# A change to a kernel

A Trainium2 kernel in raw Bass. Each change is traced through the code before it is run; then its result is given, and at the end why.

## The inputs

From the reference program:

~~~python
kernel_name = 'mk_adaln_d2_jaxref_r8_0af8b9'
~~~

The reference program's inputs, by name, type and shape:

~~~text
L0_attn_x: float32 [4, 1024, 128]
L0_attn_qkv_w: float32 [128, 384]
L0_attn_qkv_b: float32 [384]
L0_attn_out_w: float32 [128, 128]
L0_attn_out_b: float32 [128]
L0_attn_proj: float32 [16, 8, 64]
L0_ffn_Wr: float32 [128, 64]
L0_ffn_br: float32 [64]
L0_ffn_Wup: float32 [64, 128, 32]
L0_ffn_bup: float32 [64, 32]
L0_ffn_Wgate: float32 [64, 128, 32]
L0_ffn_bgate: float32 [64, 32]
L0_ffn_Wdown: float32 [64, 32, 128]
L0_ffn_bdown: float32 [64, 128]
L0_c: float32 [4, 128]
L0_wmod: float32 [128, 768]
L1_attn_W_qkv: float32 [384, 128]
L1_attn_W_out: float32 [128, 128]
L1_attn_b_out: float32 [128]
L1_ffn_w_gate: float32 [352, 128]
L1_ffn_w_up: float32 [352, 128]
L1_ffn_w_down: float32 [128, 352]
L1_c: float32 [4, 128]
L1_wmod: float32 [128, 768]
~~~

## The kernel

This version passes the check below. Parts that the changes do not touch are left out, as marked.

~~~python
from contextlib import ExitStack
import concourse.bass as bass
from concourse import mybir
F32 = mybir.dt.float32
F16 = mybir.dt.float16
BF16 = mybir.dt.bfloat16
U32 = mybir.dt.uint32
ALU = mybir.AluOpType
ACT = mybir.ActivationFunctionType
AX = mybir.AxisListType
ds = bass.ds
P = 128
NB = 4
L = 1024
T = NB * L
ST = 512
NC = L // P
WS = 64.0
NH, HD, MF = 16, 8, 64
E, HH = 64, 32
GS, NG = 64, T // 64
# ... lines 22 to 25 left out
FIRST = 1
# ... lines 27 to 29 left out
class Chain:
    def __init__(self, eng, sem, turn=None, per=0, first=0):
        self.eng, self.sem, self.turn, self.per, self.n, self.first = eng, sem, turn, per, 0, first
    def __call__(self, ins):
        self.n += 1
        ins.then_inc(self.sem, 1)
        base = 0 if self.turn is None else self.turn * self.per
        self.eng.wait_ge(self.sem, base + self.first + self.n)
    def end(self):
        assert self.turn is None or self.n == self.per, self.n
# ... lines 40 to 43 left out
def fp4_quant(nc, step, src, dst, n, w):
# ... lines 45 to 48 left out
    xn, m = w["xn"][:, 0:n], w["m"][:, 0:n]
# ... lines 50 to 53 left out
    step(nc.vector.tensor_tensor(blocks(xn), blocks(src), bc(rc), ALU.mult))
    step(nc.vector.tensor_scalar(m.bitcast(U32), xn.bitcast(U32), 0x7F800000, None, ALU.bitwise_and))
    step(nc.vector.tensor_scalar(m, m, 1.0, 1.5 * 2.0 ** 22, ALU.max, ALU.mult))
    step(nc.vector.tensor_tensor(xn, xn, m, ALU.add))
    step(nc.vector.tensor_tensor(xn, xn, m, ALU.subtract))
    return nc.vector.tensor_tensor(blocks(dst), blocks(xn), bc(sc), ALU.mult)
FP4_STEPS = 9
def program(nc, x, qkv_w, qkv_b, out_w, out_b, proj, Wr, br, Wup, bup, Wgate, bgate, Wdown, bdown,
            c0, wmod0, W_qkv1, W_out1, b_out1, w_gate, w_up, w_down, c1, wmod1, out):
    x_t = x.rearrange("b (s p) d -> (b s) p d", p=P)
    out_t = out.rearrange("b (s p) d -> (b s) p d", p=P)
    ctx = ExitStack()
    with ctx:
        def sb(name, shape, dt=F32):
            return ctx.enter_context(nc.sbuf_tensor(name, shape, dt))
        def scoped(stage):
            taken = []
            def stand(dma=()):
                for h in taken:
                    nc.sync.sem_inc(h, 16 if h in dma else FIRST)
                nc.all_engine_barrier()
            def clear():
                nums = sorted(h.num for h in taken)
                runs = [n for n in nums if n - 1 not in nums]
                for first in runs:
                    last = next(n for n in nums if n >= first and n + 1 not in nums)
                    nc.gpsimd.sem_clear(range(first, last + 1))
                nc.all_engine_barrier()
            def sem(name):
                taken.append(stage.enter_context(nc.semaphore(name)))
                return taken[-1]
            stage.callback(clear)
            return sem, stand
        bank = [ctx.enter_context(nc.psum_tensor(f"bank{i}", [P, ST], F32)) for i in range(8)]
        XT = sb("XT", [P, T])
# ... lines 89 to 94 stand in the diff
        gb_tile = sb("gb_tile", [P, NB, L // ST])
        Wf = [[sb(f"Wf{i}{j}", [P, NH * MF], F16) for j in "hl"] for i in "qk"]
        Wv = [sb(f"Wv{j}", [P, P], F16) for j in "hl"]
        bf = sb("bf", [P, 8, 2])
        bv = sb("bv", [P, P])
        Wo0 = sb("Wo0", [P, P])
        causal = sb("causal", [P, 4, P])
# ... lines 102 to 107 stand in the diff
        Wd = sb("Wd", [P, EBLK, P])
        bu, bg = sb("bu", [P, EBLK]), sb("bg", [P, EBLK])
        bd = [sb(f"bd{j}", [P, P], F16) for j in "hl"]
        spread = sb("spread", [P, EBLK, P], F16)
        ones16 = sb("ones16", [P, P], F16)
        ones32 = sb("ones32", [P, P])
        W1 = [sb(f"W1{j}", [P, 3 * P], F16) for j in "hl"]
        Wo1 = sb("Wo1", [P, P])
        wgT, wuT = sb("wgT", [P, I_FF]), sb("wuT", [P, I_FF])
        wdT = sb("wdT", [P, 3, P])
        with ExitStack() as tmp:
            sem, _ = scoped(tmp)
            def tb(name, shape, dt=F32):
                return tmp.enter_context(nc.sbuf_tensor(name, shape, dt))
            w0 = tb("w0", [P, 3 * P])
            wqkT = tb("wqkT", [P, 2 * P])
            projbd = tb("projbd", [P, NH * MF])
            bqk = tb("bqk", [P, 2])
            cT = tb("cT", [P, 2, NB])
            wm = tb("wm", [P, 2, 6 * P])
            bo = tb("bo", [P, 2])
            sgn, mag = tb("sgn", [P, 2, NB]), tb("mag", [P, 2, NB])
            wr_f, bd_f = tb("wr_f", [P, E]), tb("bd_f", [P, P])
            wu_f, wg_f = tb("wu_f", [P, E * HH]), tb("wg_f", [P, E * HH])
            w1_f, wo1_f = tb("w1_f", [P, 3, P]), tb("wo1_f", [P, P])
            wq_n, wq_q = tb("wq_n", [P, QW]), tb("wq_q", [P, QW])
            work = {k: tb("prep_" + k, [P, QW]) for k in ("xn", "m")}
            work |= {k: tb("prep_" + k, [P, QW // 16]) for k in ("sc", "rc")}
            xin = tb("xin", [P, 8, 4, P])
            s_zero = sem("prep_zero")
            s_const = sem("prep_const")
            s_load = sem("prep_load")
            s_ew = sem("prep_ew")
# ... lines 141 to 151 left out
            N_CONST = 11
            with nc.allow_non_contiguous_dma("small transposed weights"), nc.Block() as block:
                @block.gpsimd
                def _(pool):
                    step = Chain(pool, s_const)
# ... lines 157 to 159 left out
                    step(nc.gpsimd.memset(ident[:], 1.0))
                    step(nc.gpsimd.affine_select(out=ident[:], in_=ident[:], compare_op=ALU.is_equal, fill=0.0,
# ... lines 162 to 165 left out
                    step(nc.gpsimd.memset(mean_w[:], 1.0 / P))
# ... lines 167 to 174 left out
                    assert step.n == N_CONST
                @block.sync
                def _(sp):
                    def load(which, s, dst, src):
                        sp.dma_start(dst, src).then_inc(s, 16)
# ... lines 180 to 213 left out
                def _(act):
# ... lines 215 to 218 left out
                    for i in range(8):
                        act.wait_ge(s_xt[i % 2], i // 2 + 1)
                        nc.scalar.copy(XT[:, i * ST:(i + 1) * ST], bank[i % 2][:, :]).then_inc(s_xtd[i % 2], 1)
                @block.tensor
                def _(pe):
                    pe.wait_ge(s_const, 2)
                    for i in range(8):
                        pe.wait_ge(s_x[i], 16)
                        pe.wait_ge(s_xtd[i % 2], i // 2)
                        for c in range(4):
                            t = nc.tensor.transpose(bank[i % 2][:, c * P:(c + 1) * P], xin[:, i, c, :], ident[:])
                        t.then_inc(s_xt[i % 2], 1)
                    pe.wait_ge(s_silu, 1)
                    for l in range(2):
                        for j in range(6):
                            n = (l * 6 + j) * NB
                            m = nc.tensor.matmul(bank[2][:, n:n + NB], wm[:, l, j * P:(j + 1) * P], cT[:, l, :],
                                                 start=True, stop=True)
                    m.then_inc(s_mod, 1)
                    for i in range(2):
                        t = nc.tensor.transpose(bank[3][:, i * P:(i + 1) * P], w0[:, i * P:(i + 1) * P], ident[:])
                    t.then_inc(s_wqt, 1)
                    pe.wait_ge(s_wqtd, 1)
                    for i in range(2):
                        for k in range(2):
                            nc.tensor.matmul(bank[4 + 2 * i + k][:, :], wqkT[:, i * P:(i + 1) * P],
                                             projbd[:, k * ST:(k + 1) * ST], start=True, stop=True).then_inc(s_wf, 1)
                    for p in range(8):
                        m = nc.tensor.matmul(bank[3][:, 2 * p:2 * p + 2], projbd[:, p * P:(p + 1) * P], bqk[:, :],
                                             start=True, stop=True)
                    m.then_inc(s_wf, 1)
                    pe.wait_ge(s_l1, n_load[2])
                    pe.wait_ge(s_wfd, 1)
                    for i in range(3):
                        nc.tensor.transpose(bank[4][:, i * P:(i + 1) * P], w1_f[:, i, :], ident[:])
                    nc.tensor.transpose(bank[4][:, 3 * P:4 * P], wo1_f[:], ident[:]).then_inc(s_tr, 1)
                    pe.wait_ge(s_q4, 1)
                    for k, n in enumerate(NBLK):
                        for i in range(2):
                            nc.tensor.transpose(bank[5 + i][:, k * P:k * P + n],
                                                wq_q[0:n, (3 * i + k) * P:(3 * i + k + 1) * P], ident[0:n, 0:n])
                        t = nc.tensor.transpose(bank[7][0:n, k * P:(k + 1) * P],
                                                wq_q[:, 6 * P + k * P:6 * P + k * P + n], ident[:])
                    t.then_inc(s_tr, 1)
# ... lines 263 to 268 stand in the diff
                        step(nc.vector.tensor_scalar(mod[:, :, j, :], mod[:, :, j, :], 1.0, None, ALU.add))
                    for j in (2, 5):
                        step(nc.vector.tensor_scalar(sgn[:], mod[:, :, j, :], 0.0, 2.0, ALU.is_ge, ALU.mult))
                        step(nc.vector.scalar_tensor_tensor(mag[:], mod[:, :, j, :], -1.0, mod[:, :, j, :], ALU.mult, ALU.max))
                        step(nc.vector.tensor_scalar(mag[:], mag[:], 0.25, None, ALU.max))
                        step(nc.vector.scalar_tensor_tensor(mod[:, :, j, :], sgn[:], 1.0, mag[:], ALU.subtract, ALU.mult))
                    for l in range(2):
                        step(nc.vector.tensor_scalar(ga_bo[:, l, :], mod[:, l, 2, :], bo[:, l:l + 1], None, ALU.mult))
                    step(nc.vector.tensor_copy(gb_tile[:], mod[:, 1, 5, :].unsqueeze(2).to_broadcast([P, NB, L // ST])))
                    dve.wait_ge(s_wqt, 1)
                    nc.vector.tensor_copy(wqkT[:], bank[3][:, 0:2 * P]).then_inc(s_wqtd, 1)
                    dve.wait_ge(s_wf, 5)
                    for i in range(2):
                        for k in range(2):
                            hi, lo = (Wf[i][j][:, k * ST:(k + 1) * ST] for j in range(2))
                            step(nc.vector.tensor_scalar(hi, bank[4 + 2 * i + k][:, :], WS, None, ALU.mult))
                            step(nc.vector.scalar_tensor_tensor(lo, bank[4 + 2 * i + k][:, :], WS, hi, ALU.mult,
                                                                ALU.subtract))
                    nc.vector.tensor_scalar(bf[:].rearrange("p a b -> p (a b)"), bank[3][:, 0:16], WS, None,
                                            ALU.mult).then_inc(s_wfd, 1)
                    def split(hi, lo, src):
                        step(nc.vector.tensor_scalar(hi, src, WS, None, ALU.mult))
                        step(nc.vector.scalar_tensor_tensor(lo, src, WS, hi, ALU.mult, ALU.subtract))
                    split(Wv[0][:], Wv[1][:], w0[:, 2 * P:3 * P])
                    dve.wait_ge(s_l1, n_load[2])
                    fp4_quant(nc, step, wq_n[:], wq_q[:], QW, work).then_inc(s_q4, 1)
                    dve.wait_ge(s_tr, 1)
                    split(W1[0][:], W1[1][:], bank[4][:, 0:3 * P])
                    nc.vector.tensor_copy(Wo1[:], bank[4][:, 3 * P:4 * P])
                    dve.wait_ge(s_ew, n_load[1])
                    split(Wrs[0][:], Wrs[1][:], wr_f[:])
                    split(Wu[0][:], Wu[1][:], wu_f[:])
                    split(Wg[0][:], Wg[1][:], wg_f[:])
                    split(bd[0][:], bd[1][:], bd_f[:])
                    step(nc.vector.tensor_scalar(bg[:], bg[:], WS, None, ALU.mult))
                    dve.wait_ge(s_tr, 2)
                    nc.vector.tensor_copy(wgT[:], bank[5][:, 0:I_FF])
                    nc.vector.tensor_copy(wuT[:], bank[6][:, 0:I_FF])
# ... lines 307 to 374 stand in the diff
                def tb(name, shape):
                    return tmp.enter_context(nc.sbuf_tensor("att_" + name, shape, F32))
                qblk = tb("qblk", [P, 8, 2, ST])
                kp = tb("kp", [P, 8, ST])
                v1 = tb("v1", [P, 2, 4, NH, 32])
                am = tb("am", [P, NH * P])
                kt = tb("kt", [P, NH * MF])
                Sa = tb("Sa", [P, 256])
                Ss = tb("Ss", [P, 256])
                ob = tb("ob", [P, ST])
                den, rd = tb("den", [P, NH]), tb("rd", [P, NH])
                ck = tb("ck", [P, P])
                cT = tb("cT", [P, ST])
                yt = tb("yt", [P, ST])
                psF, psT, psA, psO, psS, psM = bank[0:2], bank[2], bank[3:5], bank[5], bank[6], bank[7]
                names = ("preset", "f", "qa", "qd", "ka", "v", "vd", "kt", "ktd", "A", "S", "Sd", "St", "Sv",
                         "O", "Od", "To", "den", "rd", "o2", "C", "cd", "Y", "yd", "xu")
                s = {n: sem("att_" + n) for n in names}
                s_m = [sem(f"att_m{i}") for i in range(2)]
                stand()
                with nc.Block() as block:
                    @block.gpsimd
                    def _(pool):
                        step = Chain(pool, s["preset"], first=FIRST)
                        step(nc.gpsimd.memset(qblk[64:128, :, 0, :], 0.0))
                        step(nc.gpsimd.memset(qblk[0:64, :, 1, :], 0.0))
                        step(nc.gpsimd.memset(v1[:], 0.0))
                        step(nc.gpsimd.memset(v1[:, :, :, :, HD:HD + 1], 1.0))
                    @block.tensor
                    def _(pe):
                        pe.wait_ge(s["preset"], FIRST + 4)
                        with pe.Fori(0, NB) as b:
# ... lines 407 to 409 left out
                            def post(c):
                                take_psM()
                                pe.wait_ge(s["Od"], FIRST + b * 8 + c + 1)
                                for g in range(4):
                                    t = nc.tensor.transpose(psM[:, g * P:(g + 1) * P], ob[:, g * P:(g + 1) * P],
                                                            ident[:])
                                t.then_inc(s["To"], 1)
                            def post2(c):
                                pe.wait_ge(s["o2"], FIRST + b * 8 + c + 1)
                                nc.tensor.transpose(psM[:, 0:P], ck[:], ident[:]).then_inc(s["C"], 1)
# ... lines 420 to 424 left out
                            for c in range(NC):
                                sc, cc = c // 4, c % 4
                                own = slice(cc * P, cc * P + P)
                                if cc == 0:
                                    cols = ds(b * L + sc * ST, ST)
                                    for p in range(8):
# ... lines 431 to 434 left out
                                        split_mm(nc, psF[0][:, :], Wf[0][0][:, w], Wf[0][1][:, w], Hhi[:, cols],
                                                 Hlo[:, cols]).then_inc(s["f"], 1)
                                        pe.wait_ge(s["ka"], FIRST + n)
                                        split_mm(nc, psF[1][:, :], Wf[1][0][:, w], Wf[1][1][:, w], Hhi[:, cols],
                                                 Hlo[:, cols]).then_inc(s["f"], 1)
                                    take_psM()
                                    for k in range(4):
                                        tk = ds(b * L + sc * ST + k * P, P)
                                        m = split_mm(nc, psM[:, k * P:k * P + P], Hhi[:, tk], Hlo[:, tk],
# ... lines 444 to 449 left out
                                def k_by_token(n):
                                    pe.wait_ge(s["ktd"], FIRST + b * 16 + c * 2 + n)
                                    for p in range(4):
                                        t = nc.tensor.transpose(psT[:, p * P:p * P + P], kp[:, 4 * n + p, own], ident[:])
# ... lines 454 to 506 left out
                                if c < NC - 1:
                                    pe.wait_ge(s["Sd"], FIRST + b * 7 + c + 1)
                                    for gg in range(2):
                                        t = nc.tensor.transpose(psS[:, 256 + gg * P:256 + (gg + 1) * P],
                                                                Sa[:, gg * P:(gg + 1) * P], ident[:])
# ... lines 512 to 518 left out
                    def _(act):
                        with act.Fori(0, NB) as b:
# ... lines 521 to 523 left out
                            def gated(sc):
# ... lines 525 to 527 left out
                                nc.scalar.activation(yt[:], psM[:, :], ACT.Identity, bias=ga_bo[:, 0, ds(b, 1)],
                                                     scale=mod[:, 0, 2, ds(b, 1)]).then_inc(s["yd"], 1)
                            for c in range(NC):
                                sc = c // 4
                                if c % 4 == 0:
                                    for p in range(8):
                                        n = b * 32 + sc * 16 + 2 * p
                                        act.wait_ge(s["f"], FIRST + n + 1)
                                        nc.scalar.activation(qblk[0:64, p, 0, :], psF[0][0:64, :], ACT.Relu,
                                                             bias=bf[0:64, p, 0:1]).then_inc(s["qa"], 1)
                                        act.wait_ge(s["f"], FIRST + n + 2)
                                        nc.scalar.activation(kp[:, p, :], psF[1][:, :], ACT.Relu,
                                                             bias=bf[:, p, 1:2]).then_inc(s["ka"], 1)
                                for n in range(2):
                                    act.wait_ge(s["kt"], FIRST + b * 16 + c * 2 + n + 1)
                                    nc.scalar.copy(kt[:, n * ST:(n + 1) * ST], psT[:, :]).then_inc(s["ktd"], 1)
# ... lines 544 to 552 left out
                    def _(dve):
                        with dve.Fori(0, NB) as b:
                            def divide(c):
# ... lines 556 to 558 left out
                                nc.vector.tensor_scalar(den[:], res[:, :, HD], WS * WS * 1e-6, None,
                                                        ALU.add).then_inc(s["den"], 1)
# ... lines 561 to 566 left out
                            def add_x(sc):
                                cols = ds(b * L + sc * ST, ST)
                                dve.wait_ge(s["yd"], FIRST + b * 2 + sc + 1)
                                nc.vector.tensor_tensor(XT[:, cols], XT[:, cols], yt[:], ALU.add).then_inc(s["xu"], 1)
                            for c in range(NC):
                                sc = c // 4
                                if c % 4 == 0:
                                    for p in range(8):
                                        dve.wait_ge(s["f"], FIRST + b * 32 + sc * 16 + 2 * p + 1)
                                        nc.vector.tensor_scalar(qblk[64:128, p, 1, :], psF[0][64:128, :],
                                                                bf[64:128, p, 0:1], 0.0, ALU.add,
                                                                ALU.max).then_inc(s["qd"], 1)
                                    dve.wait_ge(s["v"], FIRST + b * 2 + sc + 1)
                                    for k in range(4):
                                        nc.vector.scalar_tensor_tensor(
# ... lines 582 to 584 left out
                                            ALU.add).then_inc(s["vd"], 1)
                                for f in range(4):
                                    dve.wait_ge(s["A"], FIRST + b * 32 + c * 4 + f + 1)
                                    nc.vector.tensor_tensor(am[:, f * ST:(f + 1) * ST], psA[f % 2][:, :],
# ... lines 589 to 592 left out
                                if c < NC - 1:
# ... lines 594 to 597 left out
                                    else:
                                        nc.vector.tensor_tensor(Sa[:], Sa[:], psS[:, 0:256], ALU.add).then_inc(s["Sd"], 1)
# ... lines 600 to 605 left out
        def router():
            with ExitStack() as tmp:
                sem, stand = scoped(tmp)
                def tb(name, shape):
                    return [tmp.enter_context(nc.sbuf_tensor(f"rt_{name}{j}", shape, F32)) for j in range(2)]
# ... lines 611 to 617 left out
                with nc.Block() as block:
                    @block.tensor
                    def _(pe):
                        with pe.Fori(0, NB) as b:
                            for j in range(2):
                                pe.wait_ge(s_lg[j], FIRST + b)
                                for k in range(4):
                                    tk = ds(b * L + j * ST + k * P, P)
                                    m = split_mm(nc, bank[j][:, k * E:(k + 1) * E], Hhi[:, tk], Hlo[:, tk],
                                                 Wrs[0][:], Wrs[1][:])
                                m.then_inc(s_r[j], 1)
                            for j in range(2):
                                pe.wait_ge(s_pr[j], FIRST + b + 1)
                                pe.wait_ge(s_td[j], FIRST + b)
                                for k in range(2):
                                    t = nc.tensor.transpose(bank[2 + j][:, k * P:(k + 1) * P],
                                                            pr[j][:, 2 * k:2 * k + 2, :].rearrange("p c e -> p (c e)"),
                                                            ident[:])
                                t.then_inc(s_t[j], 1)
                    @block.scalar
                    def _(act):
                        with act.Fori(0, NB) as b:
                            for j in range(2):
                                act.wait_ge(s_lg[j], FIRST + b + 1)
                                nc.scalar.activation(ex[j][:], lg[j][:], ACT.Exp).then_inc(s_ex[j], 1)
                    @block.vector
                    def _(dve):
                        with dve.Fori(0, NB) as b:
                            step = Chain(dve, s_dve, b, 8, FIRST)
                            for j in range(2):
                                dve.wait_ge(s_r[j], FIRST + b + 1)
                                step(nc.vector.scalar_tensor_tensor(
                                    lg[j][:], bank[j][:, 0:4 * E].rearrange("p (c e) -> p c e", e=E), 1.0 / WS,
                                    brb[:].unsqueeze(1).to_broadcast([P, 4, E]), ALU.mult, ALU.add))
                                step(nc.vector.tensor_reduce(mx[j][:], lg[j][:], AX.X, ALU.max))
                                nc.vector.tensor_tensor(lg[j][:], lg[j][:], bc(mx[j][:]),
                                                        ALU.subtract).then_inc(s_lg[j], 1)
                            for j in range(2):
                                dve.wait_ge(s_ex[j], FIRST + b + 1)
                                step(nc.vector.tensor_reduce(sm[j][:], ex[j][:], AX.X, ALU.add))
                                step(nc.vector.reciprocal(rc[j][:], sm[j][:]))
                                nc.vector.tensor_tensor(pr[j][:], ex[j][:], bc(rc[j][:]), ALU.mult).then_inc(s_pr[j], 1)
                            for j in range(2):
                                dve.wait_ge(s_t[j], FIRST + b + 1)
                                nc.vector.tensor_copy(RS[:, ds(b * 512 + j * 256, 256)],
                                                      bank[2 + j][:, 0:256]).then_inc(s_td[j], 1)
                            step.end()
        def route():
            W = T // 2
            with ExitStack() as tmp:
                sem, stand = scoped(tmp)
                def tb(name, shape, dt=F32):
                    return tmp.enter_context(nc.sbuf_tensor("so_" + name, shape, dt))
                key = [tb("key0", [P, W]), tb("key1", [P, W])]
# ... lines 672 to 674 left out
                lo, stp, jn = tb("lo", [P, 1]), tb("stp", [P, 1]), tb("jn", [P, 1])
# ... lines 676 to 697 left out
                with nc.allow_low_precision("counts up to 2048, exact in float16"), nc.Block() as block:
                    @block.gpsimd
                    def _(pool):
                        step = Chain(pool, s_pc)
                        for m in (below, same_half, first_half, same_e, swap, zero32, lo):
# ... lines 703 to 722 left out
                    def _(sp):
                        sp.wait_ge(s_top, 1)
                        sp.dma_start(other[0:E, :], key[0][E:P, :]).then_inc(s_sw, 16)
                        sp.dma_start(other[E:P, :], key[0][0:E, :]).then_inc(s_sw, 16)
# ... lines 727 to 729 left out
                        for part, src in ((0, fhi), (1, flo)):
                            sp.wait_ge(s_f, part + 1)
                            for half in range(2):
                                dst = F2[E * part:E * part + E, :].rearrange("p (c a t) -> p c a t", a=2, t=P)
                                sp.dma_start(dst[:, :, half, :], src[E * half:E * half + E, :].rearrange(
# ... lines 735 to 737 left out
                    def _(pe):
                        pe.wait_ge(s_pc, N_MASKS)
                        with pe.Fori(0, ROUNDS) as r:
# ... lines 741 to 754 left out
                    def _(dve):
                        step = Chain(dve, s_dve)
                        cur, at = RS, 1
                        def exchange(size, flip):
# ... lines 759 to 761 left out
                            o = key[at][:].rearrange("p (n k) -> p n k", k=size)
# ... lines 763 to 768 left out
                            cur = key[at]
# ... lines 770 to 777 left out
                        if cur is not key[0]:
                            step(nc.vector.tensor_copy(key[0][:], cur[:]))
                        nc.vector.drain().then_inc(s_top, 1)
                        dve.wait_ge(s_sw, 32)
                        nc.vector.tensor_tensor(key[1][0:E, :], key[0][0:E, :], other[0:E, ::-1], ALU.max)
                        step(nc.vector.tensor_tensor(key[1][E:P, :], key[0][E:P, :], other[E:P, ::-1], ALU.min))
                        cur, at = key[1], 1
# ... lines 785 to 789 left out
                        step(nc.vector.tensor_reduce(G[:], groups, AX.X, ALU.add))
                        step(nc.vector.tensor_reduce(gmin[:], groups, AX.X, ALU.min))
                        dve.wait_ge(s_pc, N_MASKS)
                        with dve.Fori(0, ROUNDS) as r:
                            rs = Chain(dve, s_rnd, r, 5)
                            rs(nc.vector.tensor_scalar(th[:], kk[:], stp[:], lo[:], ALU.mult, ALU.add))
                            rs(nc.vector.tensor_tensor(cmp_[:], G[:].unsqueeze(1).to_broadcast([P, 16, 32]),
                                                       th[:].unsqueeze(2).to_broadcast([P, 16, 32]), ALU.is_ge))
                            nc.vector.tensor_reduce(cnt[:], cmp_[:], AX.X, ALU.add).then_inc(s_cnt, 1)
                            dve.wait_ge(s_tot, r + 1)
                            rs(nc.vector.tensor_scalar(jk[:], bank[0][:, 0:16], float(BUDGET), None, ALU.is_ge, ALU.add,
                                                       accum_out=jn[:]))
                            rs(nc.vector.scalar_tensor_tensor(lo[:], jn[:], stp[:], lo[:], ALU.mult, ALU.add))
                            rs(nc.vector.tensor_scalar(stp[:], stp[:], 1.0 / 16.0, None, ALU.mult))
                            rs.end()
                        step(nc.vector.tensor_scalar(gt[:], G[:], lo[:], None, ALU.is_gt))
                        nc.vector.tensor_scalar(eq[:], G[:], lo[:], None, ALU.is_equal).then_inc(s_eq, 1)
                        dve.wait_ge(s_eq, 1)
                        dve.wait_ge(s_pe, 1)
                        step(nc.vector.tensor_reduce(K[:], bank[1][:, 0:32], AX.X, ALU.add))
                        step(nc.vector.tensor_scalar(K[:], K[:], -1.0, float(BUDGET), ALU.mult, ALU.add))
                        step(nc.vector.tensor_reduce(h01[:], bank[1][:, 96:128], AX.X, ALU.add))
                        step(nc.vector.tensor_tensor_scan(cum[:], bank[1][:, 64:96], zero32[:], 0.0, ALU.add, ALU.add))
                        step(nc.vector.tensor_tensor(cum[:], cum[:], bank[1][:, 64:96], ALU.subtract))
                        step(nc.vector.scalar_tensor_tensor(pre[:], bank[1][:, 32:64], h01[:], cum[:], ALU.add, ALU.add))
                        step(nc.vector.scalar_tensor_tensor(pre[:], pre[:], K[:], eq[:], ALU.is_lt, ALU.mult))
                        nc.vector.tensor_tensor(sel[:], pre[:], gt[:], ALU.add).then_inc(s_sel, 1)
                        dve.wait_ge(s_sel, 1)
                        step(nc.vector.tensor_scalar(gm[:], sel[:], -2.0, 2.0, ALU.mult, ALU.add))
# ... lines 819 to 821 left out
                        step(nc.vector.tensor_reduce(ne[:], bank[2][:, 0:32], AX.X, ALU.add))
# ... lines 823 to 825 left out
                        step(nc.vector.tensor_scalar(key[0][:], RS[:], v[:], None, ALU.is_gt, ALU.add, accum_out=cg[:]))
                        nc.vector.tensor_copy(cg16[:], cg[:]).then_inc(s_cg, 1)
                        step(nc.vector.tensor_scalar(key[1][:], RS[:], v[:], None, ALU.is_equal))
                        dve.wait_ge(s_cgt, 1)
                        step(nc.vector.scalar_tensor_tensor(need[:], ne[:], float(GS), bank[3][:, 0:1], ALU.mult,
                                                            ALU.subtract))
                        step(nc.vector.tensor_tensor_scan(other[:], key[1][:], key[1][:], 0.0, ALU.add, ALU.max))
# ... lines 833 to 838 left out
                        step(nc.vector.tensor_scalar(nd[:], nd[:], -1.0, need[:], ALU.mult, ALU.add))
                        step(nc.vector.tensor_tensor(run, run, nd[:].unsqueeze(2).to_broadcast([P, 16, P]), ALU.is_le))
                        step(nc.vector.tensor_tensor(other[:], other[:], key[1][:], ALU.mult))
                        step(nc.vector.tensor_tensor(other[:], other[:], key[0][:], ALU.add))
# ... lines 843 to 845 left out
                        nc.vector.scalar_tensor_tensor(flo[:], other[:], FS, fhi[:], ALU.mult,
                                                       ALU.subtract).then_inc(s_f, 1)
        def experts():
            with ExitStack() as tmp:
                sem, stand = scoped(tmp)
                def tb(name):
                    return [tmp.enter_context(nc.sbuf_tensor(f"ex_{name}{j}", [P, ST], F32)) for j in range(2)]
# ... lines 853 to 859 left out
                with nc.Block() as block:
                    @block.tensor
                    def _(pe):
                        with pe.Fori(0, NB) as b:
                            for j in range(2):
                                cols = ds(b * L + j * ST, ST)
                                for k in range(EBLK + 1):
                                    if k < EBLK:
# ... lines 868 to 870 left out
                                        split_mm(nc, psU[q][:, :], Wu[0][:, w], Wu[1][:, w], Hhi[:, cols],
                                                 Hlo[:, cols]).then_inc(s_U[q], 1)
                                        pe.wait_ge(s_g[q], FIRST + use)
                                        split_mm(nc, psG[q][:, :], Wg[0][:, w], Wg[1][:, w], Hhi[:, cols],
                                                 Hlo[:, cols])
                                        pe.wait_ge(s_hh[q], FIRST + use)
                                        nc.tensor.matmul(psW[q][:, :], spread[:, k, :], F2[:, cols], start=True,
                                                         stop=True).then_inc(s_in[q], 1)
                                    if k == 0:
                                        pe.wait_ge(s_dd, FIRST + b * 2 + j)
                                        nc.tensor.matmul(psD[:, :], ones16[:], F2[:, cols], start=True,
                                                         stop=True).then_inc(s_D, 1)
                                        pe.wait_ge(s_y, FIRST + b * 2 + j)
                                        for i in range(2):
                                            nc.tensor.matmul(psY[:, :], bd[i][:], F2[:, cols], start=i == 0,
# ... lines 886 to 893 left out
                    def _(act):
                        with act.Fori(0, NB) as b:
                            for j in range(2):
                                for k in range(EBLK):
# ... lines 898 to 900 left out
                                    nc.scalar.activation(u[q][:], psU[q][:, :], ACT.Silu, bias=bu[:, k:k + 1],
                                                         scale=1.0 / WS).then_inc(s_u[q], 1)
                    @block.vector
                    def _(dve):
                        with dve.Fori(0, NB) as b:
                            for j in range(2):
                                n = b * 2 + j
                                cols = ds(b * L + j * ST, ST)
                                for k in range(EBLK):
# ... lines 910 to 912 left out
                                    nc.vector.scalar_tensor_tensor(pg[q][:], psG[q][:, :], bg[:, k:k + 1], u[q][:],
                                                                   ALU.add, ALU.mult).then_inc(s_g[q], 1)
# ... lines 915 to 918 left out
                                    if k == 1:
                                        dve.wait_ge(s_D, FIRST + n + 1)
                                        nc.vector.tensor_scalar(rec[0][:], psD[:, :], FS * 1e-6, WS, ALU.add,
# ... lines 922 to 928 left out
                                nc.vector.scalar_tensor_tensor(XT[:, cols], y[0][:], mod[:, 0, 5, ds(b, 1)],
                                                               XT[:, cols], ALU.mult, ALU.add).then_inc(s_x, 1)
        def linear_attention():
            EPS = 1e-6
            with ExitStack() as tmp:
                sem, stand = scoped(tmp)
                def tb(name, shape):
                    return tmp.enter_context(nc.sbuf_tensor("la_" + name, shape, F32))
                qT = tb("qT", [P, L])
# ... lines 938 to 940 left out
                dn, rc = tb("dn", [P, ST]), tb("rc", [P, ST])
                at = [tb(f"at{i}", [P, ST]) for i in range(2)]
                ot = [tb(f"ot{i}", [P, ST]) for i in range(2)]
# ... lines 944 to 949 left out
                with nc.Block() as block:
                    @block.gpsimd
                    def _(pool):
# ... lines 953 to 955 left out
                    def _(pe):
                        pe.wait_ge(s_one, FIRST + 2)
                        with pe.Fori(0, NB) as b:
                            for j in range(2):
                                cols = ds(b * L + j * ST, ST)
                                pe.wait_ge(s_qd[j], FIRST + b)
                                split_mm(nc, psQ[j][:, :], W1[0][:, 0:P], W1[1][:, 0:P], Hhi[:, cols],
                                         Hlo[:, cols]).then_inc(s_q[j], 1)
                            for c in range(NC + 1):
                                if c < NC:
                                    i, use = c % 2, b * 4 + c // 2
                                    tk = ds(b * L + c * P, P)
                                    pe.wait_ge(s_k[i], FIRST + use)
                                    pe.wait_ge(s_v[i], FIRST + use)
                                    split_mm(nc, psKV[i][:, 0:2 * P], Hhi[:, tk], Hlo[:, tk], W1[0][:, P:3 * P],
# ... lines 971 to 982 left out
                            for j in range(2):
                                own = slice(j * ST, (j + 1) * ST)
# ... lines 985 to 991 left out
                    def _(act):
                        with act.Fori(0, NB) as b:
# ... lines 994 to 998 left out
                            for j in range(2):
# ... lines 1000 to 1002 left out
                                nc.scalar.activation(ot[j][:], psO[:, :], ACT.Identity, bias=ga_bo[:, 1, ds(b, 1)],
                                                     scale=mod[:, 1, 2, ds(b, 1)]).then_inc(s_ot, 1)
                    @block.vector
                    def _(dve):
                        with dve.Fori(0, NB) as b:
                            for j in range(2):
                                dve.wait_ge(s_q[j], FIRST + b + 1)
                                nc.vector.tensor_scalar(qT[:, j * ST:(j + 1) * ST], psQ[j][:, :], 0.0, WS * EPS,
                                                        ALU.max, ALU.add).then_inc(s_qd[j], 1)
                            for c in range(NC):
# ... lines 1013 to 1015 left out
                                nc.vector.tensor_scalar(kt[i][:], psKV[i][:, 0:P], 0.0, WS * EPS, ALU.max,
                                                        ALU.add).then_inc(s_k[i], 1)
# ... lines 1018 to 1020 left out
                            for j in range(2):
                                n = b * 2 + j
                                dve.wait_ge(s_nd, FIRST + n + 1)
                                nc.vector.tensor_scalar(dn[:], psD[:, :], WS * WS * EPS, WS, ALU.add,
# ... lines 1025 to 1029 left out
                            for j in range(2):
                                cols = ds(b * L + j * ST, ST)
                                dve.wait_ge(s_ot, FIRST + b * 2 + j + 1)
                                nc.vector.tensor_tensor(XT[:, cols], XT[:, cols], ot[j][:], ALU.add).then_inc(s_xu[j], 1)
        def fp4_network():
            CH = ST // P
            NT = T // ST
            with ExitStack() as tmp:
                sem, stand = scoped(tmp)
                def tb(name, shape, dt=F32):
                    return tmp.enter_context(nc.sbuf_tensor("ff_" + name, shape, dt))
                hs, xq, xqT = tb("hs", [P, ST]), tb("xq", [P, ST]), tb("xqT", [P, ST])
                sg = [tb(f"sg{i}", [P, I_FF]) for i in range(2)]
                hh, hq = tb("hh", [P, CH * I_FF]), tb("hq", [P, CH * I_FF])
                hqT, xo, ot = tb("hqT", [P, 3, ST]), tb("xo", [P, ST]), tb("ot", [P, CH, P])
                work = {k: tb(k, [P, CH * I_FF]) for k in ("xn", "m")}
# ... lines 1046 to 1054 left out
                def turns(eng, prologue, turn):
                    prologue()
                    turn(0, True, True, False)
                    with eng.Fori(0, NT - 3) as r:
# ... lines 1059 to 1062 left out
                with nc.Block() as block:
                    @block.tensor
                    def _(pe):
                        def by_token(t):
                            upto(pe, s_hs, t + 1)
                            upto(pe, s_xq, t)
                            for c in range(CH):
                                m = nc.tensor.transpose(psH[:, c * P:(c + 1) * P], hs[:, c * P:(c + 1) * P], ident[:])
                            m.then_inc(s_T1, 1)
                        def quantised_back(t):
                            upto(pe, s_xq, t + 1)
                            upto(pe, s_e4, t - 2)
                            for c in range(CH):
                                m = nc.tensor.transpose(psX[:, c * P:(c + 1) * P], xq[:, c * P:(c + 1) * P], ident[:])
# ... lines 1077 to 1083 left out
                        def hidden_back(t):
                            upto(pe, s_hq, t + 1)
                            for k, n in enumerate(NBLK):
                                upto(pe, s_e3, t * 3 + k)
                                for c in range(CH):
                                    at = c * I_FF + k * P
                                    m = nc.tensor.transpose(psT[0:n, c * P:(c + 1) * P], hq[:, at:at + n], ident[:])
# ... lines 1091 to 1097 left out
                        def out_by_token(t):
                            upto(pe, s_e4, t)
                            upto(pe, s_xo, t + 1)
                            for c in range(CH):
                                m = nc.tensor.transpose(psX[:, c * P:(c + 1) * P], xo[:, c * P:(c + 1) * P], ident[:])
# ... lines 1103 to 1126 left out
                    def _(act):
                        def take_h(t):
                            upto(act, s_T1, t)
                            act.nop(nofuse=True)
                            nc.scalar.copy(hs[:], H32[:, ds(t * ST, ST)]).then_inc(s_hs, 1)
# ... lines 1132 to 1170 left out
                    def _(dve):
                        step = Chain(dve, s_dve, first=FIRST)
                        gate = gb_tile[:].rearrange("p b j -> p (b j)")
                        def quantise_x(t):
                            upto(dve, s_T1, t + 1)
                            upto(dve, s_T2, t)
                            fp4_quant(nc, step, psH[:, :], xq[:], ST, work).then_inc(s_xq, 1)
# ... lines 1178 to 1187 left out
                        def add_x(t):
                            upto(dve, s_Y, t + 1)
                            upto(dve, s_T4, t)
                            nc.vector.scalar_tensor_tensor(xo[:], psY[:, :], gate[:, ds(t, 1)], XT[:, ds(t * ST, ST)],
                                                           ALU.mult, ALU.add).then_inc(s_xo, 1)
# ... lines 1193 to 1212 left out
                        with dve.Fori(0, NT - 3) as r:
# ... lines 1214 to 1221 left out
                    def _(sp):
                        with sp.Fori(0, NT) as t:
                            sp.wait_ge(s_e4, FIRST + t + 1)
                            sp.dma_start(out_t[ds(t * CH, CH)].rearrange("c p d -> p c d"), ot[:]).then_inc(s_out, 16)
# ... lines 1226 to 1234 left out
        H32 = sb("H32", [P, T])
# ... lines 1236 to 1241 left out
_OUTS = [((NB, L, P), 'float32')]
# ... lines 1243 to 1259 left out
~~~

## The check

Each version is built for the chip and then run in the instruction-level simulator with its race detector on. The run must end, and the outputs must be finite and agree with the reference within bounds. A version can fail by a data race, a semaphore race, a deadlock, NaN or inf, wrong values, a read of memory that it has not written, or a refusal by the build. The simulator fills memory that was never written with NaN and refuses most reads of bytes that still belong to an earlier tile. The race detector takes semaphore waits and drains, with what follows from them, as order. Queue order serves between TensorE's matmuls and transposes, except in the row-tile case below; on another engine it does not order a compute instruction's write after an earlier compute instruction's read, whatever the distance. It also counts as data races, when nothing orders them, two engines on one PSUM bank and 32-partition quadrant, reads included; two matmuls from different row tiles of one tiling mode into one bank and quadrant; and two Pool instructions in which different Q7 cores both read or both write the same 16 partitions, the cores being counted from each operand's start partition. A wait on an engine's compute instruction covers its earlier compute instructions. Most reads of SBUF or PSUM bytes last written under another tensor's name are refused, padding included.

## Change 1, to the kernel above

~~~diff
--- before.py
+++ after.py
@@ -89,6 +89,7 @@
         Hhi, Hlo = sb("Hhi", [P, T], F16), sb("Hlo", [P, T], F16)
         ident = sb("ident", [P, P])
         mean_w = sb("mean_w", [P, P])
+        centre_w = sb("centre_w", [P, P])
         eps_ln = sb("eps_ln", [P, 1])
         mod = sb("mod", [P, 2, 6, NB])
         ga_bo = sb("ga_bo", [P, 2, NB])
@@ -102,6 +103,7 @@
         Wrs = [sb(f"Wrs{j}", [P, E], F16) for j in "hl"]
         brb = sb("brb", [P, E])
         RS = sb("RS", [P, T // 2])
+        key = [sb(f"key{i}", [P, T // 2]) for i in range(2)]
         F2 = sb("F2", [P, T], F16)
         Wu = [sb(f"Wu{j}", [P, E * HH], F16) for j in "hl"]
         Wg = [sb(f"Wg{j}", [P, E * HH], F16) for j in "hl"]
@@ -263,6 +265,8 @@
                 @block.vector
                 def _(dve):
                     step = Chain(dve, s_dve)
+                    dve.wait_ge(s_const, N_CONST)
+                    nc.vector.tensor_tensor(centre_w[:], ident[:], mean_w[:], ALU.subtract)
                     dve.wait_ge(s_mod, 1)
                     step(nc.vector.tensor_copy(mod[:].rearrange("p l j b -> p (l j b)"), bank[2][:, 0:12 * NB]))
                     for j in (1, 4):
@@ -307,68 +311,71 @@
                     for k, n in enumerate(NBLK):
                         nc.vector.tensor_copy(wdT[0:n, k, :], bank[7][0:n, k * P:(k + 1) * P])
         def layer_norm(tag, l, j0, h32=None):
+            NJ = 4
             with ExitStack() as tmp:
                 sem, stand = scoped(tmp)
                 def tb(name, dt=F32):
-                    return [tmp.enter_context(nc.sbuf_tensor(f"{tag}_{name}{j}", [P, ST], dt)) for j in range(2)]
-                xc, sq, rs, xn, hf = tb("xc"), tb("sq"), tb("rs"), tb("xn"), tb("hf")
-                mean, var = bank[0:2], bank[2:4]
-                s_mean, s_xc, s_sq, s_var, s_rs, s_xn, s_h, s_lo = (
-                    [sem(f"{tag}_{n}{j}") for j in range(2)]
-                    for n in ("mean", "xc", "sq", "var", "rs", "xn", "h", "lo"))
-                s_ln, s_hi = sem(f"{tag}_ln"), sem(f"{tag}_hi")
-                cols = lambda b, j: ds(b * L + j * ST, ST)
+                    return [tmp.enter_context(nc.sbuf_tensor(f"{tag}_{name}{j}", [P, ST], dt)) for j in range(NJ)]
+                sq, rs, xn = tb("sq"), tb("rs"), tb("xn")
+                hf = tb("hf") if h32 is None else None
+                cen, var = bank[0:4], bank[4:8]
+                s_cen, s_sq, s_var, s_ln, s_rs, s_xn, s_h, s_hi, s_lo = (
+                    sem(f"{tag}_{n}") for n in ("cen", "sq", "var", "ln", "rs", "xn", "h", "hi", "lo"))
+                cols = lambda t, j: ds(t * NJ * ST + j * ST, ST)
                 stand()
                 with nc.Block() as block:
                     @block.tensor
                     def _(pe):
-                        with pe.Fori(0, NB) as b:
-                            for j in range(2):
-                                pe.wait_ge(s_xc[j], FIRST + b)
-                                nc.tensor.matmul(mean[j][:, :], mean_w[:], XT[:, cols(b, j)], start=True,
-                                                 stop=True).then_inc(s_mean[j], 1)
-                            for j in range(2):
-                                pe.wait_ge(s_sq[j], FIRST + b + 1)
+                        with pe.Fori(0, NB // 2) as t:
+                            for j in range(NJ):
+                                pe.wait_ge(s_xn, FIRST + t * NJ)
+                                nc.tensor.matmul(cen[j][:, :], centre_w[:], XT[:, cols(t, j)], start=True,
+                                                 stop=True).then_inc(s_cen, 1)
+                            for j in range(NJ):
+                                pe.wait_ge(s_sq, FIRST + t * NJ + j + 1)
+                                pe.wait_ge(s_ln, FIRST + t * NJ)
                                 nc.tensor.matmul(var[j][:, :], mean_w[:], sq[j][:], start=True,
-                                                 stop=True).then_inc(s_var[j], 1)
+                                                 stop=True).then_inc(s_var, 1)
                     @block.scalar
                     def _(act):
-                        with act.Fori(0, NB) as b:
-                            for j in range(2):
-                                act.wait_ge(s_xc[j], FIRST + b + 1)
-                                nc.scalar.activation(sq[j][:], xc[j][:], ACT.Square).then_inc(s_sq[j], 1)
-                            for j in range(2):
-                                act.wait_ge(s_var[j], FIRST + b + 1)
+                        with act.Fori(0, NB // 2) as t:
+                            for j in range(NJ):
+                                act.wait_ge(s_cen, FIRST + t * NJ + j + 1)
+                                nc.scalar.activation(sq[j][:], cen[j][:, :], ACT.Square).then_inc(s_sq, 1)
+                            for j in range(NJ):
+                                act.wait_ge(s_var, FIRST + t * NJ + j + 1)
+                                act.wait_ge(s_xn, FIRST + t * NJ)
                                 nc.scalar.activation(rs[j][:], var[j][:, :], ACT.Ln, bias=eps_ln[:]).then_inc(s_ln, 1)
-                            for j in range(2):
-                                act.wait_ge(s_ln, FIRST + b * 2 + j + 1)
-                                nc.scalar.activation(rs[j][:], rs[j][:], ACT.Exp, scale=-0.5).then_inc(s_rs[j], 1)
-                            for j in range(2):
-                                act.wait_ge(s_xn[j], FIRST + b + 1)
-                                if h32 is None:
-                                    act.wait_ge(s_lo[j], FIRST + b)
-                                dst = hf[j][:] if h32 is None else h32[:, cols(b, j)]
+                            for j in range(NJ):
+                                act.wait_ge(s_ln, FIRST + t * NJ + j + 1)
+                                nc.scalar.activation(rs[j][:], rs[j][:], ACT.Exp, scale=-0.5).then_inc(s_rs, 1)
+                            for j in range(NJ):
+                                b = t * 2 + j // 2
+                                act.wait_ge(s_xn, FIRST + t * NJ + j + 1)
+                                dst = Hhi if h32 is None else h32
                                 act.nop(nofuse=True)
-                                nc.scalar.activation(dst, xn[j][:], ACT.Identity, bias=mod[:, l, j0, ds(b, 1)],
-                                                     scale=mod[:, l, j0 + 1, ds(b, 1)]).then_inc(s_h[j], 1)
+                                nc.scalar.activation(dst[:, cols(t, j)], xn[j][:], ACT.Identity,
+                                                     bias=mod[:, l, j0, ds(b, 1)],
+                                                     scale=mod[:, l, j0 + 1, ds(b, 1)]).then_inc(s_hi, 1)
                     @block.vector
                     def _(dve):
-                        with dve.Fori(0, NB) as b:
-                            for j in range(2):
-                                dve.wait_ge(s_mean[j], FIRST + b + 1)
-                                dve.wait_ge(s_xn[j], FIRST + b)
-                                nc.vector.tensor_tensor(xc[j][:], XT[:, cols(b, j)], mean[j][:, :],
-                                                        ALU.subtract).then_inc(s_xc[j], 1)
-                            for j in range(2):
-                                dve.wait_ge(s_rs[j], FIRST + b + 1)
-                                nc.vector.tensor_tensor(xn[j][:], xc[j][:], rs[j][:], ALU.mult).then_inc(s_xn[j], 1)
+                        with dve.Fori(0, NB // 2) as t:
+                            for j in range(NJ):
+                                b = t * 2 + j // 2
+                                dve.wait_ge(s_rs, FIRST + t * NJ + j + 1)
+                                dve.wait_ge(s_hi, FIRST + t * NJ)
+                                nc.vector.tensor_tensor(xn[j][:], cen[j][:, :], rs[j][:], ALU.mult).then_inc(s_xn, 1)
+                                if h32 is None:
+                                    dve.wait_ge(s_xn, FIRST + t * NJ + j + 1)
+                                    dve.wait_ge(s_lo, FIRST + t * NJ)
+                                    nc.vector.tensor_scalar(hf[j][:], xn[j][:], mod[:, l, j0 + 1, ds(b, 1)],
+                                                            mod[:, l, j0, ds(b, 1)], ALU.mult, ALU.add).then_inc(s_h, 1)
                             if h32 is None:
-                                for j in range(2):
-                                    dve.wait_ge(s_h[j], FIRST + b + 1)
-                                    nc.vector.tensor_copy(Hhi[:, cols(b, j)], hf[j][:]).then_inc(s_hi, 1)
-                                    dve.wait_ge(s_hi, FIRST + b * 2 + j + 1)
-                                    nc.vector.tensor_tensor(Hlo[:, cols(b, j)], hf[j][:], Hhi[:, cols(b, j)],
-                                                            ALU.subtract).then_inc(s_lo[j], 1)
+                                for j in range(NJ):
+                                    dve.wait_ge(s_hi, FIRST + t * NJ + j + 1)
+                                    dve.wait_ge(s_h, FIRST + t * NJ + j + 1)
+                                    nc.vector.tensor_tensor(Hlo[:, cols(t, j)], hf[j][:], Hhi[:, cols(t, j)],
+                                                            ALU.subtract).then_inc(s_lo, 1)
         def causal_attention():
             with ExitStack() as tmp:
                 sem, stand = scoped(tmp)
~~~

### Trace

1. Hunks in order.
- Persistent `centre_w` [P,P] F32 is added.
- Persistent `key0`/`key1` [P, 2048] F32 are added, 16 KiB per partition.
- The prep vector block gains a wait on `s_const` for `N_CONST`, and a subtract that writes `centre_w`.
- `layer_norm` is rewritten. Four 512-column tiles run per turn over 2 turns. `cen` is banks 0-3 and `var` is banks 4-7, with `sq`, `rs`, `xn` and optional `hf` times four. Nine single semaphores replace the pairs, and `xc` goes away. ACT writes `Hhi` or `h32`, and DVE writes `hf` and `Hlo`.

2. Is the new `key` a clash? `route` still makes its own local `key = [tb("key0"...)`, named `so_key0`, so Python scoping shadows the outer list. Nothing printed reads the outer tensors, so they cost only space.

3. Space, in KiB per partition.
- XT 16, Hhi/Hlo 16, the three [P,P] matrices 1.5.
- Wf 8, Wv/bv/Wo0 1.5, causal 2, Wrs/brb 0.5.
- RS 8, key 16, F2 8, Wu 8, Wg 8, Wd 8 (EBLK = 64*32/128 = 16 by the shapes).
- bd 0.5, spread 4, ones 0.75, W1 1.5, Wo1 0.5, wgT/wuT at most 3, wdT 1.5.
- The sum is about 113.

Attention adds qblk 32, kp 16, v1 16, am 8, kt 4, Sa/Ss 2, ob, cT and yt 6, and ck with the small ones under 1, so about 85. The peak is about 198 against the roughly 208 usable that the Trainium skill's SBUF page gives. Prep adds about 66 (xin 16, wu_f/wg_f 16, quantiser tiles about 19, wm 6, and others), giving about 180. The new `layer_norm` adds 32. `H32` (16) is created after the stage functions are defined. Whether it comes before or after the calls to attention is in left-out lines. If it came before attention the sum would be about 214, so this stays an open risk.

4. `centre_w`: who writes its inputs? Pool's chain writes `ident` by its first steps and `mean_w` later, and `assert step.n == N_CONST` makes the count reach 11. `dve.wait_ge(s_const, N_CONST)` therefore covers both. Each Pool step waits on its own semaphore, and the printed steps depend on no DVE result, so the new wait is met. Both inputs and the output are full [P,P] SBUF F32, all starting at partition 0, which is legal. The write has no increment. The next printed neighbour, `tensor_copy(mod...)`, touches other bytes. The reader is PE in a later stage, past the block end and the `all_engine_barrier` in `clear()` and `stand()`. The value is I - 1/128, which is symmetric, so the `lhsT.T` convention is harmless and the matmul gives x minus its feature mean.

5. PE, t=0. `s_xn >= 1` is met by `stand()`'s increment of FIRST. Four matmuls fill banks 0-3 and `s_cen` goes to 2,3,4,5. For `var[j]`, `s_sq >= 2+j` holds after Square j, and `s_ln >= 1` is met at once. Columns: t*2048 + j*512; t=1, j=3 ends at 4096 = T. Output 512 fp32 fills one bank.

6. PE, t=1. Does rewriting bank j collide with its readers? `s_xn >= 5` means that all four DVE multiplies of t=0 have finished. ACT's Square of the same bank is behind it through sq, var, ln, rs, xn. For `var[j]`, `s_ln >= 5` covers all four Ln reads. Both banks are free when written.

7. ACT Square, t=1: it overwrites `sq[j]`, which PE's var matmul read in t=0. `s_cen >= 6+j` is raised by a PE instruction queued after those matmuls, and a wait on it covers them. ACT had also waited `s_var >= 5` in t=0. Square and the later DVE read of the same bank are ordered through `s_rs`, so two readers never meet there.

8. Ln writes `rs[j]`. The t=0 DVE readers end before `s_xn >= 5`. Exp waits `s_ln >= 1 + 4t + j + 1` before reading what Ln wrote, with `s_ln` raised only by ACT. DVE then waits `s_rs >= 1 + 4t + j + 1`. The removed per-j pairs are matched by in-order counts from one engine each.

9. DVE `xn[j]` at t=1 has two earlier readers. ACT's Identity is covered by `dve.wait_ge(s_hi, FIRST + t * NJ)` = 5. DVE's own `tensor_scalar` into `hf[j]` is on a queue that does not order write after read. The t=0 Hlo loop waited `s_h >= 2..5`, so those reads are complete. In the same turn `dve.wait_ge(s_xn, 1+4t+j+1)` stands between writing xn and reading it, which also answers the stale-read hazard of back-to-back Vector instructions. In the h32 form the `s_hi` wait alone suffices, since no DVE read exists.

10. `hf[j]` at t=1: its reader was the Hlo subtract of t=0, and `s_lo >= 5` covers all four. The Hlo loop waits `s_hi` for ACT's `Hhi` columns and `s_h` for `hf`. `s_hi` is now raised by ACT only, `s_lo` and `s_h` by DVE only, so no wait has rival increments. With h32, `s_h` and `s_lo` are untouched after `stand()` and nobody waits on them.

11. Deadlock? ACT's order is Square×4, Ln×4, Exp×4, Identity×4. DVE's xn j needs Exp j only, and at t=0 `s_hi >= 1` is preset. Identity j needs xn j. DVE's Hlo loop needs Identity j, which ACT reaches with no DVE wait beyond xn. PE at t=1 needs only xn of t=0. ACT's Square at t=1 needs PE. No cycle appears on either turn.

12. Values. Batch index `b = t*2 + j//2`: t=0 gives 0,0,1,1 and t=1 gives 2,2,3,3, matching 1024 columns per batch. `mod[..., j0+1]` is the scale and `j0` the shift, in both the ACT form and the DVE `mult, add` form. ACT rounds its own affine into F16 while DVE computes fp32 `hf`; Hlo is the difference from the actual `Hhi`, so their sum still tracks `hf`. Centring by matmul has rounding comparable to the mean subtraction. FP4 steps can amplify tiny differences, a modest risk.

13. Operand rules. The xn multiply has one PSUM and one SBUF input. ACT reads PSUM F32 and writes SBUF. The two [P,1] scalars share F32. No Pool instruction touches PSUM.

14. Weighing. No race, rival increment, cycle or unwritten read was found. The riskiest new access is DVE's rewrite of `xn[j]` while `hf` and Identity may still read it; the `s_hi` wait and the preceding turn's `s_h` waits close it. Remaining doubts are the unseen place of `H32` against a 198 KiB attention peak, and FP4 sensitivity. The forecast is that it passes.

Verdict before the run: it passes the check (chance of passing: 83 in 100).

### Result

The version passed the check.

## Why change 1 passed

A near version deadlocked:

~~~text
DeadlockException: Deadlock detected!
simulate(): machine quiescent with 6 timeline(s) still parked — deadlock:
  Core 0: DVE waits for ACT, ACT waits for PE, PE waits for DVE.
  The program has branches, so an instruction said to be still to come may never run.
  Core 0: DVE is stuck at I-607 (RegisterAlu, just before kernel.py:367): ln0_rs (Sem131) is 1 and must be >= 2. ACT I-525 (Activation, kernel.py:351) would add 1, but comes 15 instructions after I-501, where ACT is stuck; 3 more instructions would add to it.
[cut]
~~~

From that version to this one:

~~~diff
--- before.py
+++ after.py
@@ -329,10 +329,10 @@
                         with pe.Fori(0, NB // 2) as t:
                             for j in range(NJ):
-                                pe.wait_ge(s_xn, FIRST + t * NJ + j)
+                                pe.wait_ge(s_xn, FIRST + t * NJ)
                                 nc.tensor.matmul(cen[j][:, :], centre_w[:], XT[:, cols(t, j)], start=True,
                                                  stop=True).then_inc(s_cen, 1)
                             for j in range(NJ):
                                 pe.wait_ge(s_sq, FIRST + t * NJ + j + 1)
-                                pe.wait_ge(s_ln, FIRST + t * NJ + j)
+                                pe.wait_ge(s_ln, FIRST + t * NJ)
                                 nc.tensor.matmul(var[j][:, :], mean_w[:], sq[j][:], start=True,
                                                  stop=True).then_inc(s_var, 1)
@@ -345,5 +345,5 @@
                             for j in range(NJ):
                                 act.wait_ge(s_var, FIRST + t * NJ + j + 1)
-                                act.wait_ge(s_xn, FIRST + t * NJ + j)
+                                act.wait_ge(s_xn, FIRST + t * NJ)
                                 nc.scalar.activation(rs[j][:], var[j][:, :], ACT.Ln, bias=eps_ln[:]).then_inc(s_ln, 1)
                             for j in range(NJ):
@@ -364,9 +364,9 @@
                                 b = t * 2 + j // 2
                                 dve.wait_ge(s_rs, FIRST + t * NJ + j + 1)
-                                dve.wait_ge(s_hi, FIRST + t * NJ + j)
+                                dve.wait_ge(s_hi, FIRST + t * NJ)
                                 nc.vector.tensor_tensor(xn[j][:], cen[j][:, :], rs[j][:], ALU.mult).then_inc(s_xn, 1)
                                 if h32 is None:
                                     dve.wait_ge(s_xn, FIRST + t * NJ + j + 1)
-                                    dve.wait_ge(s_lo, FIRST + t * NJ + j)
+                                    dve.wait_ge(s_lo, FIRST + t * NJ)
                                     nc.vector.tensor_scalar(hf[j][:], xn[j][:], mod[:, l, j0 + 1, ds(b, 1)],
                                                             mod[:, l, j0, ds(b, 1)], ALU.mult, ALU.add).then_inc(s_h, 1)
~~~

The likeliest break is the four-tile turn itself. ACT issues all four Squares before any Ln, so PE must fill all four `cen` banks before any `xn` of that turn exists. `pe.wait_ge(s_xn, FIRST + t * NJ)` allows this. At t=0 it asks for 1, preset by `stand()`. At t=1 it asks for 5, meaning every bank's DVE reader has finished.

With `+ j` in the near version, `cen[1]` needs `s_xn` at 2, so the multiply of tile 0. That multiply needs `s_rs` at 2, which is the message's "ln0_rs (Sem131) is 1 and must be >= 2". Exp 0 would give it, but ACT is still held before it, likely at Square 1 waiting for `s_cen` at 3, which PE has not issued. This is the printed ring DVE, ACT, PE.

From the code, not run separately, two more `+ j` waits could not be met at t=0. Ln 1 would need `s_xn` at 2 before Exp 0, and `hf[1]` would need `s_lo` at 2 before the Hlo loop. The `+ j` on `s_ln` and `s_hi` closes no cycle alone.

The deciding rule comes from the code: a reuse wait may count only increments that the queues can reach before it.

On a chip. No chip run of this version is shown, and a pass in the simulator leaves that open.

The trace in hindsight. The forecast was right. Step 11, with step 5's "`s_xn >= 1` is met", decided it: the issue orders plus turn-based counts leave no cycle. One phrase in step 11 is false, "PE at t=1 needs only xn of t=0": the `var` matmuls there also wait for `s_sq` at 6 + j and `s_ln` at 5, both reachable. Step 14 named the `xn[j]` rewrite as riskiest, while the near version broke at the `cen` wait. Steps 3 and 4 rested partly on left-out lines (`I_FF`, `QW`, the place of the stage calls, some Pool steps). The pass settles the space doubt for this build and FP4 sensitivity for the check's inputs.

To carry over. When a loop turn is widened and semaphores are merged across its tiles, check at the first turn that each buffer-reuse wait counts only completions of earlier turns, or ones that every engine's issue order can reach before it.
